# A change to a kernel

A Trainium2 kernel in raw Bass. Each change is traced through the code before it is run; then its result is given, and at the end why.

## The inputs

From the reference program:

~~~python
kernel_name = 'mk_seq_preln_d2_jaxref_r4_1a75cc'
~~~

The reference program's inputs, by name, type and shape:

~~~text
L0_attn_x: float32 [2, 1024, 1024]
L0_attn_wq: float32 [1024, 1024]
L0_attn_wk: float32 [1024, 256]
L0_attn_wv: float32 [1024, 256]
L0_attn_wo: float32 [1024, 1024]
L0_ffn_W_res: float32 [16, 1024]
L0_ffn_W_pre: float32 [4, 1024]
L0_ffn_W_post: float32 [4, 1024]
L0_ffn_H_res_base: float32 [4, 4]
L0_ffn_H_pre_base: float32 [4]
L0_ffn_H_post_base: float32 [4]
L0_ffn_gate: float32 [1]
L0_ffn_W_branch: float32 [256, 256]
L1_attn_Wq: float32 [1024, 1024]
L1_attn_Wk: float32 [1024, 256]
L1_attn_Wv: float32 [1024, 256]
L1_attn_Wo: float32 [1024, 1024]
L1_ffn_W_base: float32 [1024, 1024]
L1_ffn_b_base: float32 [1024]
L1_ffn_W_gate: float32 [8, 1024]
L1_ffn_W_thr: float32 [1024]
L1_ffn_b_thr: float32 [1]
L1_ffn_A_w: float32 [8, 16, 1024]
L1_ffn_B_w: float32 [8, 1024, 16]
~~~

## The kernel

This version passes the check below. Parts that the changes do not touch are left out, as marked.

~~~python
from contextlib import ExitStack, contextmanager
import numpy as np
import concourse.bass as bass
from concourse import mybir
F32 = mybir.dt.float32
F32R = mybir.dt.float32r
BF16 = mybir.dt.bfloat16
ALU = mybir.AluOpType
ACT = mybir.ActivationFunctionType
AX = mybir.AxisListType
P = 128
B, S, D = 2, 1024, 1024
# ... lines 13 to 16 left out
HD = 32
NG = 8
GH = 4
BANK = 512
# ... lines 21 to 29 left out
UNITS = [(qc, ki) for qc in range(NQC) for ki in range(4 * qc + 4)]
NU = len(UNITS)
DIAGONAL = [e for e, (qc, ki) in enumerate(UNITS) if ki >= 4 * qc]
CHUNK_END = [e for e, (qc, ki) in enumerate(UNITS) if ki == 4 * qc + 3]
def unit_offset(e):
    qc, ki = UNITS[e]
    return max(0, ki * P - qc * BANK)
def score_uses():
    out = []
    for qt in range(ST_):
        for kc in range(qt // 4 + 1):
            n = min(BANK, (qt + 1) * P - kc * BANK)
            m = BANK // n if BANK % n == 0 else 1
            for h in range(0, GH, m):
                out.append((qt, kc, n, tuple(range(h, h + m)), kc == qt // 4))
    return out
USES = score_uses()
SECOND_HALF = [qt for qt, *_ in USES].index(ST_ // 2)
# ... lines 48 to 55 left out
    after = {step: [] for unit in steps for step in unit}
# ... lines 57 to 83 left out
            after[steps[i][0]] += [("XS", i)]
            after[steps[i][2]] += [("XN", i)]
            after[steps[i + 2][1]] += [("XT", i)]
            after[steps[i + 2][2]] += [("XC", i)] + [("XL", i + NX_AHEAD)] * (i + NX_AHEAD < ST_)
        first = [("XL", i) for i in range(NX_AHEAD)]
        for i in range(PIECES):
            after[steps[10][i * 3 // PIECES]] += [("P", "next", i)]
    order = [("ST", 0, 0), ("ST", 0, 1)] + ([("HI", 1), ("LO", 1), ("RS", 1)] if full_s else []) + first
    for unit in steps:
        for step in unit:
            order += [step] + after[step]
    return order + [("NORM", 1)]
def prologue():
    order = []
    for p in range(6):
        for c in range(2):
            for i in range(PIECES):
                order += [("P", p, c, i)]
        if p in VALUES:
            order += [("VT", p, 0), ("VT", p, 1)]
    out, k, n = [], 0, 0
    for step in order:
        out.append(step)
        if step[0] == "P" and (4, 0) <= step[1:3] <= (5, 0):
            n += 1
            while k * S_STEPS < n * len(USES) and k < len(USES):
                out.append(("S", k))
                k += 1
            if n == S_STEPS:
                out.append(("MT", 0))
    assert k == len(USES)
    return out[PIECES:]
S_STEPS = 3 * PIECES - 5
VALUES = (3, 4)
LO_ORDER = (0, 1, 2, 5)
def bank_plan(order, spare=()):
    last, plan, n, held = {}, {}, 0, None
    for step in order:
        what = step[0]
        if what == "P" and step[-1] == 0:
            held = spare[len([k for k in plan if k[0] == "P"]) % len(spare)] if spare else \
                min((0, 1), key=lambda x: last.get(x, -1))
            plan[step[:-1]] = [None, held, last.get(held, -1)]
        if what == "P" and step[-1] == PIECES - 1:
            plan[step[:-1]][0] = n
            last[held], held = n, None
            n += 1
        if what in ("S", "MT", "VT"):
            bank = min((x for x in (0, 1) if x != held), key=lambda x: last.get(x, -1))
            plan[step] = [n, bank, last.get(bank, -1)]
            last[bank] = n
            n += 1
    return plan, n
def attention(nc, sem, layer, x_in, wqkv, cos_in, sin_in, swap, oT_d):
    kT_d = nc.dram_tensor(f"kT_{layer}", (2, B, NG * HD, S), F32, kind="Internal").ap()
    q_d = nc.dram_tensor(f"q_{layer}", (2, 2, P, S), F32, kind="Internal").ap()
    m_d = nc.dram_tensor(f"rowmax_{layer}", (2, GH * ST_, P), F32, kind="Internal").ap()
    scale = 1.0 / float(np.sqrt(np.float32(HD)))
    s = {n: sem(f"a{layer}_{n}") for n in (
        "const", "table", *(f"xf{i}" for i in range(NX_BUF)), *(f"xl{i}" for i in range(NX_AHEAD)), "stats", "pow", "z_ready", "zT_ready", "zT_hi", "zT_evac",
# ... lines 144 to 150 stand in the diff
    stacked, k_stacked = [[s[f"qs{i}{c}"] for c in range(2)] for i in range(2)], (s["ks0"], s["ks1"])
    QS, KS = 3 * 16, 3 * 16
    ZT0, W0, SH0, R0, E0, PV0, AC0, N0, ST0, DMA0 = 4, 2, 1, 4, 2, 2, 2, 1, 2, 16
    pro, body, body6, body7 = prologue(), iteration(), iteration(proj=False), iteration(False, False)
    ahead7 = iteration(False, False, True)
    plan_pro, U_PRO = bank_plan(pro, spare=(2, 3, 4, 5))
    plan = {id(order): bank_plan(order)[0] for order in (body, body6, body7, ahead7)}
    U_IT, U_IT6 = bank_plan(body)[1], bank_plan(body6)[1]
    U_BATCH = U_PRO + 6 * U_IT + U_IT6 + 1
    RB = 20
    with ExitStack() as ctx:
        def sb(name, shape, dt=F32):
            return ctx.enter_context(nc.sbuf_tensor(f"a{layer}_{name}", shape, dt))
        ident = sb("ident", [P, P])
        edge = sb("edge", [P, BANK], BF16)
        ones = sb("ones", [P, HD])
        nhalf = sb("nhalf", [P, 1])
        cos = sb("cos", [P, S])
        sin = sb("sin", [P, S])
        xin = [sb(f"xin{i}", [P, D]) for i in range(2)]
        stat = [sb(f"stat{i}", [P, 2, 6]) for i in range(2)]
        mv = [sb(f"mv{i}", [P, 4]) for i in range(2)]
        xT = [sb(f"xT_{n}", [P, KC, S], F32R) for n in ("hi", "lo")]
        wraw = [sb(f"wraw{i}", [P, KC, P]) for i in range(2)]
        w = [[sb(f"w_{n}{i}", [P, KC, P], F32R) for n in ("hi", "lo")] for i in range(2)]
        rot = [sb(f"rot{i}", [P, BANK]) for i in range(2)]
        swp = [sb(f"swp{i}", [P, BANK]) for i in range(2)]
        stg = [sb(f"stg_{n}", [P, S], F32R) for n in ("hi", "lo")]
        qst = [sb(f"qst{i}", [P, GH, S], F32R) for i in range(2)]
        kst = [sb(f"kst{i}", [P, S], F32R) for i in range(2)]
        vT = sb("vT", [P, S])
        vall = sb("vall", [P, ST_, NG * HD])
        vg = [sb(f"vg{i}", [P, ST_, HD]) for i in range(2)]
        prob = [sb(f"prob{i}", [P, GH, BANK]) for i in range(2)]
        mx = sb("mx", [P, 2, GH * ST_])
        mT = sb("mT", [GH * ST_, P])
        pvs = sb("pvs", [P, BANK])
        dens = sb("dens", [P, BANK])
        oT = [sb(f"oT{i}", [P, BANK]) for i in range(2)]
        pst = ctx.enter_context(nc.psum_tensor(f"a{layer}_pst", [P, 2, 2, BANK], F32))
        psh = ctx.enter_context(nc.psum_tensor(f"a{layer}_psh", [P, 2, BANK], F32))
        ppv = ctx.enter_context(nc.psum_tensor(f"a{layer}_ppv", [P, BANK], F32))
        pden = ctx.enter_context(nc.psum_tensor(f"a{layer}_pden", [P, BANK], F32))
        xbuf = [x[:, :] for x in xin] + [p[:, 2 * i:2 * i + 2, :].rearrange("p h n -> p (h n)")
                                         for p in prob for i in range(2)]
        x_next = [x[:, :] for x in xin] + [vT[:, :], wraw[0][:, :, :].rearrange("p k n -> p (k n)")]
        mx_hq = [mx[:, i, :].rearrange("p (h q) -> p h q", q=ST_) for i in range(2)]
        block = ctx.enter_context(nc.Block())
        def bank(i):
            return psh[:, i, :] if i < 2 else pst[:, (i - 2) // 2, i % 2, :]
        def pst_banks(k, half):
            return pst[:, k % 2, half, :]
        def psh_banks(k, half):
            return psh[:, half, :]
        def batches(eng, batch):
            with eng.Fori(0, B - 1) as b:
                batch(b, False)
            batch(B - 1, True)
        def over_groups(b, eng, group, last):
            u0 = 1 + b * U_BATCH + U_PRO
            with eng.Fori(0, NG // 2 - 1) as j:
                for par in range(2):
                    group(body, b, j * 2 + par, j, par, u0 + (j * 2 + par) * U_IT)
            group(body6, b, NG - 2, NG // 2 - 1, 0, u0 + 6 * U_IT)
            group(body7 if last else ahead7, b, NG - 1, NG // 2 - 1, 1, u0 + 6 * U_IT + U_IT6)
        @block.sync
        def _(sp):
            def load_w(n, chunk, par):
                sp.wait_ge(s["w_ready"], n + 1)
                sp.dma_start(wraw[par][:, :, :], wqkv[chunk]).then_inc(w_loaded[par], 16)
            def store_k(b, p):
                sp.wait_ge(s["q_lo"], b * RB + 2 * p + 2)
                for part in range(2):
                    sp.dma_start(kT_d[part, ds(b, 1), p * P:(p + 1) * P, :].rearrange("o p n -> p (o n)"),
                                 stg[part][:, :].bitcast(F32)).then_inc(s["k_out"], 16)
            def stack_queries(u, par, c):
                cols = slice(c * BANK, (c + 1) * BANK)
                for part in range(2):
                    sp.dma_start(q_d[par, part, :, cols], stg[part][:, cols].bitcast(F32)).then_inc(s["q_out"], 16)
                sp.wait_ge(s["q_out"], (u + 1) * 32)
                for row, part in enumerate((0, 1, 0)):
                    sp.dma_start(qst[par][row * HD:(row + 1) * HD, :, cols].bitcast(F32),
                                 q_d[par, part, :, cols].rearrange("(h p) n -> p h n", p=HD))\
                        .then_inc(stacked[par][c], 16)
            def stack_keys(b, g, par):
                for row, part in enumerate((0, 0, 1)):
                    src = kT_d[part, ds(b, 1), ds(g * HD, HD), :].rearrange("o p n -> p (o n)")
                    sp.dma_start(kst[par][row * HD:(row + 1) * HD, :].bitcast(F32), src).then_inc(k_stacked[par], 16)
            def row_max(b, g, par):
                n = b * NG + g
# ... lines 241 to 247 stand in the diff
                sp.dma_start(oT_d[ds(g, 1), :, ds(b * ST_ + qc * 4, 4), :].rearrange("o p t n -> p (o t) n"),
                             oT[qc][:, :].rearrange("p (t n) -> p t n", n=P)).then_inc(o_stored[qc], 16)
            def group(order, b, g, gh, par, u):
                n = b * NG + g
                for what, k, *_ in order:
                    if what == "WL":
                        load_w(b * N_WCHUNK + g + 8, g + 8, par)
                    if what == "RS" and k == 0:
                        sp.wait_ge(s["st_ready"], ST0 + (n * NU + CHUNK_END[0]) * 2 + 2)
                        sp.wait_ge(s["q_lo"], b * RB + 4 + (g + 2) * 2 + 1)
                        stack_queries(b * 2 * NG + (g + 2) * 2, par, 0)
                    if what == "RK":
                        sp.wait_ge(s["st_ready"], ST0 + n * 2 * NU + 2 * NU)
                        sp.sem_inc(s["sp_turn"], 1)
                        stack_keys(b, g + 2, par)
                    if what == "RS" and k == 1:
                        sp.wait_ge(s["q_lo"], b * RB + 4 + (g + 1) * 2 + 2)
                        stack_queries(b * 2 * NG + (g + 1) * 2 + 1, 1 - par, 1)
                    if what == "MT":
                        row_max(b, g + 1, 1 - par)
                    if what == "NORM":
                        store_o(b, g, k)
                    if what == "XL":
                        if k == 0:
                            sp.wait_ge(s["w_ready"], W0 + (b + 1) * N_WCHUNK + 1)
                            sp.sem_inc(s["sp_turn"], 1)
                        if k >= NX_AHEAD:
                            sp.wait_ge(s["zT_ready"], ZT0 + ((b + 1) * ST_ + k - NX_AHEAD) * 2 + 2)
                            sp.sem_inc(s["sp_turn"], 1)
                        sp.dma_start(x_next[k % NX_AHEAD], x_in[ds((b + 1) * S + k * P, P), :])\
                            .then_inc(x_loaded[k % NX_AHEAD], 16)
            for credited in (s["m_out"], *o_stored):
                sp.sem_inc(credited, DMA0)
            for k in range(ST_):
                if k == NX_BUF:
                    load_w(0, 0, 0)
                    sp.dma_start(cos[:, :], cos_in).then_inc(s["table"], 16)
                    sp.dma_start(sin[:, :], sin_in).then_inc(s["table"], 16)
                    load_w(1, 1, 1)
                if k >= NX_BUF:
                    sp.wait_ge(s["zT_ready"], ZT0 + (k - NX_BUF) * 2 + 2)
                sp.dma_start(xbuf[k % NX_BUF], x_in[k * P:(k + 1) * P, :]).then_inc(x_first[k % NX_BUF], 16)
            def batch(b, last):
                sp.wait_ge(s["zT_ready"], ZT0 + (b + 1) * 2 * ST_)
                sp.sem_inc(s["sp_turn"], 1)
                for p in range(2, 8):
                    load_w(b * N_WCHUNK + p, p, p % 2)
                    if p in (2, 3):
                        store_k(b, p - 2)
                    if p in (4, 7):
                        g = p // 7
                        sp.wait_ge(s["k_out"], b * 64 + 64)
                        sp.sem_inc(s["sp_turn"], 1)
                        sp.wait_ge(s["st_ready"], ST0 + b * NG * 2 * NU)
                        sp.sem_inc(s["sp_turn"], 1)
                        if g == 1:
                            row_max(b, 0, 0)
                        stack_keys(b, g, g)
                        for c in range(2 - g):
                            sp.wait_ge(s["q_lo"], b * RB + 4 + 2 * g + c + 1)
                            stack_queries(b * 2 * NG + g * 2 + c, g, c)
                over_groups(b, sp, group, last)
            batches(sp, batch)
            for qc in range(NQC):
                sp.wait_ge(o_stored[qc], DMA0 + 16 * B * NG)
            for par in range(2):
                sp.wait_ge(w_loaded[par], 16 * (B * N_WCHUNK // 2 + 1))
        @block.gpsimd
        def _(pool):
            def reciprocal_deviation(tile, k):
                pool.wait_ge(s["stats"], tile + 1)
                pool.tensor_tensor(mv[k % 2][:, 3:4], mv[k % 2][:, 2:3], nhalf[:, :], ALU.pow).then_inc(s["pow"], 1)
            def copy_v(b, g, par):
                pool.sem_inc(s["pool_turn"], 1)
                pool.tensor_copy(vg[par][:, :, :], vall[:, :, ds(g * HD, HD)]).then_inc(s["vg_ready"], 1)
            def group(order, b, g, gh, par, u):
                n = b * NG + g
                for what, e, *half in order:
                    if what == "ST" and half == [1] and e in DIAGONAL:
                        off = unit_offset(e)
                        pool.wait_ge(s["exp_done"], E0 + (n * NU + e) * 2 + 2)
                        pool.sem_inc(s["pool_turn"], 1)
                        blk = prob[e % 2][:, :, off:off + P]
                        pool.affine_select(out=blk, in_=blk, compare_op=ALU.is_ge, fill=0.0, base=0,
                                           pattern=[[0, GH], [1, P]], channel_multiplier=-1)\
                            .then_inc(s["mask_done"], 1)
                    if what == "XS":
                        reciprocal_deviation((b + 1) * ST_ + e, e)
                if order is body:
                    pool.wait_ge(s["pv_done"], PV0 + n * NU + NU)
                    copy_v(b, g + 2, par)
            pool.memset(ident[:, :], 0.0)
            pool.memset(edge[:, :], 0.0)
# ... lines 341 to 349 stand in the diff
                               base=0, pattern=[[-1, P]], channel_multiplier=1)
# ... lines 351 to 356 stand in the diff
                copy_v(b, 1, 1)
                over_groups(b, pool, group, last)
            batches(pool, batch)
        @block.scalar
        def _(act):
            def w_hi(n, half_n, par):
                act.wait_ge(w_loaded[par], half_n * 16 + 16)
                act.wait_ge(s["roped"], 2 * n + 2)
                act.activation(w[par][0][:, :, :], wraw[par][:, :, :], ACT.Copy).then_inc(s["w_hi"], 1)
            def xT_hi(tile, k, banks):
                for half in range(2):
                    act.wait_ge(s["zT_ready"], ZT0 + tile * 2 + half + 1)
                    act.activation(xT[0][:, 4 * half:4 * half + 4, k * P:(k + 1) * P],
                                   banks(k, half).rearrange("p (k n) -> p k n", n=P), ACT.Copy).then_inc(s["zT_hi"], 1)
            def part_hi(n, c):
                act.wait_ge(s["roped"], R0 + 2 * n + c + 1)
                act.activation(stg[0][:, c * BANK:(c + 1) * BANK], rot[c][:, :], ACT.Copy).then_inc(s["q_hi"], 1)
            def group(order, b, g, gh, par, u):
                n = b * NG + g
                for what, k, *part in order:
                    if what == "ST":
                        off = unit_offset(k)
                        half = part[0]
                        if half == 0:
                            act.wait_ge(s["pv_done"], n * NU + k + 1)
                        act.wait_ge(s["st_ready"], ST0 + (n * NU + k) * 2 + half + 1)
                        act.activation(prob[k % 2][:, 2 * half:2 * half + 2, off:], pst[:, half, :, off:],
                                       ACT.Exp, scale=scale).then_inc(s["exp_done"], 1)
                    if what == "PV" and part == [1] and k in CHUNK_END:
                        q = n * 2 + CHUNK_END.index(k)
                        act.wait_ge(s["pv_done"], PV0 + n * NU + k + 1)
                        act.wait_ge(s["norm_done"], q + 1)
                        act.copy(pvs[:, :], ppv[:, :]).then_inc(s["acc_copied"], 1)
                        act.copy(dens[:, :], pden[:, :]).then_inc(s["acc_copied"], 1)
                    if what == "WS":
                        w_hi(b * N_WCHUNK + g + 7, b * 6 + gh + 3 + par, 1 - par)
                    if what == "XC":
                        xT_hi((b + 1) * ST_ + k, k, psh_banks)
                    if what == "HI" and k == 0:
                        act.wait_ge(stacked[1 - par][0], (b * 4 + gh + par + 1) * QS)
                        part_hi(b * N_WCHUNK + g + 6, 0)
                    if what == "HI" and k == 1:
                        act.wait_ge(stacked[par][1], (b * 4 + gh + 1) * QS)
                        part_hi(b * N_WCHUNK + g + 5, 1)
            act.drain().then_inc(s["exp_done"], E0)
            act.drain().then_inc(s["acc_copied"], AC0)
            for k in range(ST_):
                xT_hi(k, k, pst_banks)
                if k == 1:
                    w_hi(0, 0, 0)
            def batch(b, last):
                for p in range(6):
                    w_hi(b * N_WCHUNK + p + 1, b * 6 + (p + 1) // 2, (p + 1) % 2)
                    if p == 1:
                        act.wait_ge(s["k_out"], b * 64 + 32)
                    if p == 2:
                        act.wait_ge(s["k_out"], b * 64 + 64)
                    if p == 5:
                        act.wait_ge(stacked[0][0], (b * 4 + 1) * QS)
# ... lines 416 to 421 left out
        def _(dve):
# ... lines 423 to 435 left out
                dve.wait_ge(s["pow"], tile + 1)
                dve.tensor_scalar(buf, buf, mv[k % 2][:, 0:1], mv[k % 2][:, 3:4], ALU.subtract, ALU.mult)\
                    .then_inc(s["z_ready"], 1)
            def xT_lo(tile, k, banks):
                for half in range(2):
                    dve.wait_ge(s["zT_hi"], tile * 2 + half + 1)
                    at = (slice(None), slice(4 * half, 4 * half + 4), slice(k * P, (k + 1) * P))
                    dve.tensor_tensor(xT[1][at], banks(k, half).rearrange("p (k n) -> p k n", n=P),
                                      xT[0][at].bitcast(F32), ALU.subtract).then_inc(s["zT_evac"], 1)
            def rotate(u, at, c):
                dve.drain()
                dve.wait_ge(s["sh_ready"], u + 1)
                dve.tensor_tensor(rot[c][:, :], bank(at), cos[:, c * BANK:(c + 1) * BANK], ALU.mult)
                dve.stream_shuffle(swp[c][:, :], bank(at), swap).then_inc(s["sh_free"], 1)
# ... lines 450 to 458 left out
            def maximum(u, at, k):
                qt, kc, n, heads, last = USES[k]
                m = len(heads)
                dve.wait_ge(s["sh_ready"], u + 1)
                if last:
                    dve.sem_inc(s["dve_turn"], 1)
                    for i, h in enumerate(heads):
                        scores = psh[:, at, i * n:(i + 1) * n]
                        part = dve.tensor_tensor_reduce(scores, scores, edge[:, BANK - n:], 1.0, 2 * MASKED,
                                                        ALU.add, ALU.max, mx_hq[kc][:, h, qt:qt + 1])
                else:
                    part = dve.tensor_reduce(mx_hq[kc][:, heads[0]:heads[0] + m, qt],
                                             psh[:, at, 0:m * n].rearrange("p (m n) -> p m n", n=n), AX.X, ALU.max)
                part.then_inc(s["sh_free"], 1)
            def max_rows(u, at):
# ... lines 474 to 476 left out
                dve.tensor_copy(mT[:, :], psh[0:GH * ST_, at, 0:P]).then_inc(s["sh_free"], 1)
                dve.drain().then_inc(s["mT_ready"], 1)
            def group(order, b, g, gh, par, u):
                n = b * NG + g
                for step in order:
                    what, k = step[:2]
                    if what == "P" and step[-1] == PIECES - 1:
                        i, at, _ = plan[id(order)][step[:-1]]
                        rotate(u + i, at, 0 if k == "next" else k)
                    if what == "S":
                        i, at, _ = plan[id(order)][step]
                        maximum(u + i, at, k)
                    if what == "MT":
                        i, at, _ = plan[id(order)][step]
                        dve.drain()
                        dve.wait_ge(s["m_out"], DMA0 + (n + 1) * 16)
                        max_rows(u + i, at)
# ... lines 494 to 530 left out
            def batch(b, last):
                w_lo(b * N_WCHUNK + 1, 1)
                for step in pro:
                    what, p = step[:2]
                    if what == "P":
                        c, piece = step[2:]
                        if piece < PIECES - 1:
                            continue
                        i, at, _ = plan_pro[step[:-1]]
                        u = 1 + b * U_BATCH + i
                        if c == 0:
                            w_lo(b * N_WCHUNK + p + 1, (p + 1) % 2)
                        if p in VALUES:
                            dve.wait_ge(s["sh_ready"], u + 1)
                            dve.tensor_copy(vT[:, c * BANK:(c + 1) * BANK], bank(at)).then_inc(s["sh_free"], 1)
                            dve.drain().then_inc(s["roped"], 1)
                        else:
                            rotate(u, at, c)
                        if c == 1 and p not in VALUES:
                            for h in range(2 if p < 5 else 1):
                                part_lo(b * RB + 2 * LO_ORDER.index(p) + h, h)
                    if what == "VT":
                        i, at, _ = plan_pro[step]
                        c = step[2]
                        dve.wait_ge(s["sh_ready"], 1 + b * U_BATCH + i + 1)
                        dve.tensor_copy(vall[:, 4 * c:4 * c + 4, (p - VALUES[0]) * P:(p - VALUES[0] + 1) * P],
                                        bank(at).rearrange("p (k n) -> p k n", n=P)).then_inc(s["sh_free"], 1)
                        dve.drain().then_inc(s["v_ready"], 1)
                    if what == "S":
                        i, at, _ = plan_pro[step]
                        maximum(1 + b * U_BATCH + i, at, p)
                    if what == "MT":
                        i, at, _ = plan_pro[step]
                        dve.drain()
                        dve.wait_ge(s["m_out"], DMA0 + b * NG * 16)
                        max_rows(1 + b * U_BATCH + i, at)
                over_groups(b, dve, group, last)
            batches(dve, batch)
        @block.tensor
        def _(pe):
            def project(n, u, where, par, c, piece):
                _, at, prev = where
                if piece == 0:
                    pe.wait_ge(s["w_ready"], W0 + n + 1)
                    pe.wait_ge(s["sh_free"], SH0 + u + prev + 1)
                passes = [(k, a, x) for k in range(KC) for a, x in ((0, 0), (0, 1), (1, 0))]
                step = len(passes) // PIECES
                for i in range(piece * step, (piece + 1) * step):
                    k, a, x = passes[i]
                    mm = pe.matmul(bank(at), w[par][a][:, k, :], xT[x][:, k, c * BANK:(c + 1) * BANK],
                                   start=(i == 0), stop=(i == len(passes) - 1))
                if piece == PIECES - 1:
                    mm.then_inc(s["sh_ready"], 1)
            def x_transposes(tile, k, buf, banks, n_banks):
                pe.wait_ge(s["z_ready"], tile + 1)
                for half in range(2):
                    pe.wait_ge(s["zT_evac"], ZT0 + tile * 2 + half + 1 - n_banks)
                    for i in range(4):
                        tr = pe.transpose(banks(k, half)[:, i * P:(i + 1) * P],
                                          buf[:, (4 * half + i) * P:(4 * half + i + 1) * P], ident[:, :])
                    tr.then_inc(s["zT_ready"], 1)
            def row_scores(u, where, par, k):
                _, at, prev = where
# ... lines 594 to 601 stand in the diff
                _, at, prev = where
                pe.wait_ge(s["mx_ready"], n + 1)
                pe.wait_ge(s["sh_free"], SH0 + u + prev + 1)
                pe.transpose(psh[0:GH * ST_, at, 0:P], mx[:, 0, :], ident[:, :]).then_inc(s["sh_ready"], 1)
            def group(order, b, g, gh, par, u):
                n = b * NG + g
                for step in order:
                    what, k = step[:2]
                    if what == "XT":
                        if k == 0:
                            pe.wait_ge(s["sh_free"], SH0 + u)
                            pe.sem_inc(s["pe_turn"], 1)
                        x_transposes((b + 1) * ST_ + k, k, x_next[k % NX_AHEAD], psh_banks, 2)
                    if what == "P" and k == "next":
                        if step[-1] == 0:
                            pe.wait_ge(s["zT_evac"], ZT0 + (b + 2) * 2 * ST_)
                            pe.sem_inc(s["pe_turn"], 1)
                        project((b + 1) * N_WCHUNK, u, plan[id(order)][step[:-1]], 0, 0, step[-1])
                    elif what == "P":
                        project(b * N_WCHUNK + g + 6, u, plan[id(order)][step[:-1]], par, k, step[-1])
                    if what == "S":
                        if k == 0:
                            pe.wait_ge(k_stacked[1 - par], (b * 4 + gh + par + 1) * KS)
                        if k in (0, SECOND_HALF):
                            pe.wait_ge(stacked[1 - par][int(k > 0)], (b * 4 + gh + par + 1) * QS)
                        row_scores(u, plan[id(order)][step], 1 - par, k)
                    if what == "MT":
                        transpose_max(n + 1, u, plan[id(order)][step])
                    if what == "ST":
                        qc, ki = UNITS[k]
                        half = step[2]
                        off = min(unit_offset(k), BANK // 2)
                        if k == 0 and half == 0:
# ... lines 635 to 642 stand in the diff
                        qc, ki = UNITS[k]
                        off = unit_offset(k)
                        part = step[2]
                        if part == 0:
                            if k == 0:
                                pe.wait_ge(s["vg_ready"], n + 1)
                            if k in DIAGONAL:
                                pe.wait_ge(s["mask_done"], n * len(DIAGONAL) + DIAGONAL.index(k) + 1)
                            else:
                                pe.wait_ge(s["exp_done"], E0 + (n * NU + k) * 2 + 2)
                            if ki == 0:
                                pe.wait_ge(s["acc_copied"], (n * 2 + qc) * 2 + 2)
                        acc, lhs = ((ppv, vg[par][:, ki, :]), (pden, ones[:, :]))[part]
                        for h in range(GH):
                            mm = pe.matmul(acc[h * HD:(h + 1) * HD, off:], lhs, prob[k % 2][:, h, off:],
                                           start=(ki == 0), stop=(ki == 4 * qc + 3), skip_group_check=True)
                        if part == 1:
                            mm.then_inc(s["pv_done"], 1)
            pe.wait_ge(s["const"], 1)
            pe.sem_inc(s["zT_ready"], ZT0)
            pe.sem_inc(s["pv_done"], PV0)
            pe.sem_inc(s["st_ready"], ST0)
            for k in range(ST_):
                x_transposes(k, k, xbuf[k % NX_BUF], pst_banks, 4)
                if k >= ST_ // 2:
                    if k == ST_ // 2:
                        pe.wait_ge(s["zT_evac"], ZT0 + ST_)
                    for i in range(2 * PIECES // ST_):
                        project(0, 0, (0, 0, -1), 0, 0, (k - ST_ // 2) * 2 * PIECES // ST_ + i)
            def batch(b, last):
# ... lines 673 to 678 stand in the diff
                    u = 1 + b * U_BATCH
                    if what == "P":
                        project(b * N_WCHUNK + p, u, plan_pro[step[:-1]], p % 2, step[2], step[3])
                    if what == "VT":
                        _, at, prev = plan_pro[step]
                        c = step[2]
                        if c == 0:
                            pe.wait_ge(s["roped"], R0 + (b * N_WCHUNK + p) * 2 + 2)
                        pe.wait_ge(s["sh_free"], SH0 + u + prev + 1)
                        for k in range(4):
                            tr = pe.transpose(psh[:, at, k * P:(k + 1) * P],
                                              vT[:, (4 * c + k) * P:(4 * c + k + 1) * P], ident[:, :])
                        tr.then_inc(s["sh_ready"], 1)
                    if what == "S":
                        if p == 0:
                            pe.wait_ge(k_stacked[0], (b * 4 + 1) * KS)
                        if p in (0, SECOND_HALF):
                            pe.wait_ge(stacked[0][int(p > 0)], (b * 4 + 1) * QS)
                        row_scores(u, plan_pro[step], 0, p)
                    if what == "MT":
                        transpose_max(b * NG, u, plan_pro[step])
                pe.wait_ge(s["sh_free"], SH0 + 1 + b * U_BATCH + U_PRO)
                pe.sem_inc(s["pe_turn"], 1)
                over_groups(b, pe, group, last)
            batches(pe, batch)
def output_projection(nc, sem, layer, oT_d, wo, x_in, x_out):
    s = {n: sem(f"o{layer}_{n}") for n in (
        *(f"wl{k}" for k in range(KC)), "w_hi", "w_lo", "ol0", "ol1", "o_hi", "o_lo", "x0", "x1", "mm", "sum", "st0", "st1")}
    w_loaded, o_loaded, x_loaded, stored = ([s[f"wl{k}"] for k in range(KC)], (s["ol0"], s["ol1"]), (s["x0"], s["x1"]),
                                            (s["st0"], s["st1"]))
    M0, L0, S0, DMA0 = 8, 2, 4, 16
    TURNS = NT // 4
    with ExitStack() as ctx:
        def sb(name, shape, dt=F32):
            return ctx.enter_context(nc.sbuf_tensor(f"o{layer}_{name}", shape, dt))
        wraw = [sb(f"wraw{k}", [P, D]) for k in range(KC)]
        w = [sb(f"w_{n}", [P, KC, D], F32R) for n in ("hi", "lo")]
        oraw = [sb(f"oraw{i}", [P, NG, 2 * P]) for i in range(2)]
        o = [[sb(f"o_{n}{i}", [P, NG, 2 * P], F32R) for n in ("hi", "lo")] for i in range(2)]
        xres = [sb(f"xres{i}", [P, D]) for i in range(2)]
        pout = ctx.enter_context(nc.psum_tensor(f"o{layer}_pout", [P, 2, 2, BANK], F32))
        block = ctx.enter_context(nc.Block())
        @block.sync
        def _(sp):
            def load_w(k):
                sp.dma_start(wraw[k][:, :], wo[k * P:(k + 1) * P, :]).then_inc(w_loaded[k], 16)
            def load_o(i, par):
                sp.wait_ge(s["o_lo"], i + 1)
                sp.dma_start(oraw[par][:, :, :].rearrange("p g (t n) -> p g t n", n=P),
                             oT_d[:, :, ds(i * 2, 2), :].rearrange("g p t n -> p g t n")).then_inc(o_loaded[par], 16)
            for i in range(2):
                sp.sem_inc(stored[i], DMA0)
            load_w(0)
            load_o(0, 0)
            for k in range(1, KC):
                load_w(k)
            load_o(1, 1)
            def turn(j, more):
                for q in range(4):
                    sp.wait_ge(stored[q % 2], DMA0 + (j * 2 + q // 2) * 16)
                    sp.dma_start(xres[q % 2][:, :], x_in[ds((j * 4 + q) * P, P), :]).then_inc(x_loaded[q % 2], 16)
                    if q % 2 == 1:
                        sp.wait_ge(s["sum"], S0 + (j * 4 + q) * 2)
                        sp.dma_start(x_out[ds((j * 4 + q - 1) * P, P), :], xres[0][:, :]).then_inc(stored[0], 16)
                        if more:
                            load_o(j * 2 + 2 + q // 2, q // 2)
                        sp.wait_ge(s["sum"], S0 + (j * 4 + q) * 2 + 2)
                        sp.dma_start(x_out[ds((j * 4 + q) * P, P), :], xres[1][:, :]).then_inc(stored[1], 16)
            with sp.Fori(0, TURNS - 1) as j:
                turn(j, True)
            turn(TURNS - 1, False)
            for i in range(2):
                sp.wait_ge(stored[i], DMA0 + 16 * NT // 2)
        @block.scalar
        def _(act):
            def o_hi(i, i_half, par):
                act.wait_ge(o_loaded[par], i_half * 16 + 16)
                act.wait_ge(s["mm"], M0 - 4 + i * 4)
# ... lines 757 to 767 left out
        def _(dve):
# ... lines 769 to 780 left out
            def turn(j, more):
                for q in range(4):
# ... lines 783 to 787 left out
                    for half in range(2):
                        cols = slice(half * BANK, (half + 1) * BANK)
                        dve.wait_ge(s["mm"], M0 + (j * 4 + q) * 2 + half + 1)
# ... lines 791 to 796 left out
        def _(pe):
            pe.sem_inc(s["mm"], M0)
            def turn(j, first=False):
                for q in range(4):
# ... lines 801 to 808 left out
                    for products in groups:
                        pe.wait_ge(s["sum"], (j * 4 + q) * 2 + products[-1][1] + 1)
                        for i, (k, half, a, x) in enumerate(products):
                            if len(groups) == 1 and i % 6 == 0:
                                pe.wait_ge(s["w_lo"], k + 1)
                            mm = pe.matmul(pout[:, q % 2, half, :], o[par][a][:, k, (q % 2) * P:(q % 2 + 1) * P],
# ... lines 815 to 817 left out
                            if k == KC - 1 and a == 1:
                                mm.then_inc(s["mm"], 1)
# ... lines 820 to 822 left out
NS = 4
C = D // NS
NL = NS * NS + 2 * NS
SINKHORN_ITERS = 50
TAU = 0.1
def mixing_layer(nc, sem, oT_d, wo, x_in, w24, base24, gate, w_branch, x_out):
    s = {n: sem(f"h_{n}") for n in (
        "const", "small", *(f"wl{k}" for k in range(KC)), "w_hi", "w_lo", "ol0", "ol1", "o_hi", "o_lo", "x0", "x1", "mm", "sum",
# ... lines 831 to 836 left out
    with ExitStack() as ctx:
        def sb(name, shape, dt=F32):
            return ctx.enter_context(nc.sbuf_tensor(f"h_{name}", shape, dt))
# ... lines 840 to 867 left out
        pout = ctx.enter_context(nc.psum_tensor("h_pout", [P, 2, BANK], F32))
        pz = ctx.enter_context(nc.psum_tensor("h_pz", [P, 2, BANK], F32))
        plg = ctx.enter_context(nc.psum_tensor("h_plg", [P, 2, BANK], F32))
        ppre = ctx.enter_context(nc.psum_tensor("h_ppre", [P, BANK], F32))
        py = ctx.enter_context(nc.psum_tensor("h_py", [P, BANK], F32))
# ... lines 873 to 888 left out
        def _(sp):
# ... lines 890 to 898 left out
            for i in range(2):
                sp.sem_inc(x_loaded[i], DMA0)
# ... lines 901 to 934 left out
        def _(act):
            def o_hi(t, j, par):
                act.wait_ge(o_loaded[par], j * 16 + 16)
                act.wait_ge(s["mm"], 2 * t + 2)
# ... lines 939 to 978 left out
            act.wait_ge(s["mm"], M0 + 2 * NT)
# ... lines 980 to 1006 left out
        def _(dve):
# ... lines 1008 to 1020 left out
            def turn(t, j, par, first, last):
# ... lines 1022 to 1024 left out
                for half in range(2):
                    cols = x[:, ds(t, 1), half * BANK:(half + 1) * BANK].rearrange("p o n -> p (o n)")
                    dve.wait_ge(s["mm"], M0 + 2 * t + half + 1)
# ... lines 1028 to 1128 left out
        def _(pe):
            def project(t, par):
                pe.wait_ge(s["o_lo"], L0 + t + 1)
                for half in range(2):
                    pe.wait_ge(s["sum"], 2 * t + half + 1)
                    passes = [(k, a, b) for k in range(KC) for a, b in ((0, 0), (0, 1), (1, 0))]
                    for i, (k, a, b) in enumerate(passes):
                        mm = pe.matmul(pout[:, half, :], o[:, par, a, k, :], w[:, b, k, half * BANK:(half + 1) * BANK],
                                       start=(i == 0), stop=(i == len(passes) - 1))
                    mm.then_inc(s["mm"], 1)
# ... lines 1139 to 1146 left out
            def logits(t, par):
                pe.wait_ge(s["read"], t + 1)
                pe.wait_ge(s["zT"], ZT0 + 2 * t + 2)
                for k in range(KC):
                    mm = pe.matmul(plg[:, par, 0:NL], zT[par][:, k, :], w24_sb[:, k, :],
                                   start=(k == 0), stop=(k == KC - 1))
                mm.then_inc(s["logit"], 1)
            pe.wait_ge(s["const"], 1)
            pe.sem_inc(s["mm"], M0)
            pe.sem_inc(s["zT_ready"], ZR0)
            pe.sem_inc(s["logit"], LG0)
            pe.sem_inc(s["pre_ready"], PR0)
            pe.sem_inc(s["y_ready"], YR0)
            pe.sem_inc(s["mix"], MI0)
            pe.wait_ge(s["o_lo"], L0 + 1)
            for k in range(KC):
                pe.wait_ge(s["w_lo"], k + 1)
                for half in range(2):
                    for i, (a, b) in enumerate(((0, 0), (0, 1), (1, 0))):
                        mm = pe.matmul(pout[:, half, :], o[:, 0, a, k, :], w[:, b, k, half * BANK:(half + 1) * BANK],
                                       start=(k == 0 and i == 0), stop=(k == KC - 1 and i == 2),
                                       skip_group_check=True)
                    if k == KC - 1:
                        mm.then_inc(s["mm"], 1)
# ... lines 1171 to 1182 left out
            with pe.Fori(0, NT) as t:
# ... lines 1184 to 1186 left out
                for c in range(C // P):
                    for n in range(NS):
                        mm = pe.matmul(ppre[:, c * P:(c + 1) * P], z[0][:, n * C + c * P:n * C + (c + 1) * P],
                                       dg[0][:, n, :], start=(n == 0), stop=(n == NS - 1))
                mm.then_inc(s["pre_ready"], 1)
                pe.wait_ge(s["y"], t + 1)
                pe.wait_ge(s["preT"], PT0 + t + 1)
                for k in range(C // P):
                    mm = pe.matmul(py[:, 0:C], preT[:, k, :], wb[:, k, :], start=(k == 0), stop=(k == C // P - 1))
                mm.then_inc(s["y_ready"], 1)
            pe.wait_ge(s["y"], Y0 + NT)
            with pe.Fori(0, NT // 2) as j:
                for par in range(2):
                    t = j * 2 + par
                    pe.wait_ge(s["mixed"], t + 1)
                    for i in range(HALF):
                        for n in range(NS + 1):
# ... lines 1204 to 1207 left out
                            mm = pe.matmul(pout[:, par, i * C:(i + 1) * C], dg[par][:, i * (NS + 1) + n, :], rhs,
                                           start=(n == 0), stop=(n == NS), skip_group_check=True)
                    mm.then_inc(s["mix"], 1)
NE, NR = 8, 16
ER = NE * NR
NX = 256
# ... lines 1214 to 1216 left out
def expert_ffn(nc, sem, x_in, w_base, w_small, w_b, bias, b_thr, x_out):
# ... lines 1218 to 1225 left out
    with ExitStack() as ctx:
        def sb(name, shape, dt=F32):
            return ctx.enter_context(nc.sbuf_tensor(f"e_{name}", shape, dt))
# ... lines 1229 to 1248 left out
        pex = ctx.enter_context(nc.psum_tensor("e_pex", [P, 2, BANK], F32))
        pout = ctx.enter_context(nc.psum_tensor("e_pout", [P, 2, 2, BANK], F32))
# ... lines 1251 to 1262 left out
        def _(sp):
# ... lines 1264 to 1269 left out
            for q in range(4):
                sp.sem_inc(stored[q], DMA0)
# ... lines 1272 to 1298 left out
                pool.tensor_tensor(mv[par][:, 3:4], mv[par][:, 2:3], nhalf[:, :], ALU.pow).then_inc(s["pow"], 1)
# ... lines 1300 to 1428 left out
        def _(pe):
# ... lines 1430 to 1438 left out
            def products(t, par, last=False, first=False):
# ... lines 1440 to 1444 left out
                for k in range(KC):
                    for a, b in THREE:
                        mm = pe.matmul(pex[:, par, 0:NX], zT[par][a][:, k, :], wsmall[b][:, k, :],
                                       start=(n == 0), stop=(n == 3 * KC - 1))
                        n += 1
                mm.then_inc(s["ex"], 1)
# ... lines 1451 to 1468 left out
                for half in range(2):
                    for n, (a, b) in enumerate(THREE):
                        mm = pe.matmul(pout[:, par, half, :], hwT[a][:, :], wexp[b][:, half * BANK:(half + 1) * BANK],
                                       start=False, stop=(n == 2))
                    mm.then_inc(s["out"], 1)
            pe.wait_ge(s["const"], 1)
            pe.sem_inc(s["zT_ready"], ZR0)
# ... lines 1476 to 1555 left out
~~~

## The check

Each version is built for the chip and then run in the instruction-level simulator with its race detector on. The run must end, and the outputs must be finite and agree with the reference within bounds. A version can fail by a data race, a semaphore race, a deadlock, NaN or inf, wrong values, a read of memory that it has not written, or a refusal by the build. The simulator fills memory that was never written with NaN and refuses most reads of bytes that still belong to an earlier tile.

## Change 1, to the kernel above

~~~diff
--- before.py
+++ after.py
@@ -144,7 +144,7 @@
         "wl0", "wl1", "w_hi", "w_ready", "sh_ready", "sh_free", "roped", "q_hi", "q_lo", "v_ready",
         "k_out", "q_out", "qs00", "qs01", "qs10", "qs11", "ks0", "ks1", "mx_ready", "mT_ready", "m_out", "mr0", "mr1", "st_ready",
         "exp_done", "mask_done", "pv_done", "acc_copied", "norm_done", "vg_ready", "os0", "os1",
-        "pool_turn", "dve_turn", "sp_turn", "pe_turn")}
+        "padded", "pool_turn", "dve_turn", "sp_turn", "pe_turn")}
     x_first, x_loaded = [s[f"xf{i}"] for i in range(NX_BUF)], [s[f"xl{i}"] for i in range(NX_AHEAD)]
     w_loaded = (s["wl0"], s["wl1"])
     max_row, o_stored = (s["mr0"], s["mr1"]), (s["os0"], s["os1"])
@@ -241,7 +241,7 @@
                 sp.wait_ge(s["mT_ready"], n + 1)
                 sp.dma_start(m_d[par], mT[:, :]).then_inc(s["m_out"], 16)
                 sp.wait_ge(s["m_out"], DMA0 + n * 16 + 16)
-                sp.dma_start(qst[par][96:97, :, :].rearrange("o h n -> o (h n)").bitcast(F32),
+                sp.dma_start(qst[par][P - 1:P, :, :].rearrange("o h n -> o (h n)").bitcast(F32),
                              m_d[par].rearrange("a (o n) -> o (a n)", o=1)).then_inc(max_row[par], 16)
             def store_o(b, g, qc):
                 sp.wait_ge(s["norm_done"], N0 + (b * NG + g) * 2 + qc + 1)
@@ -341,9 +341,6 @@
             pool.memset(ones[:, :], 1.0)
             pool.memset(nhalf[:, :], -0.5)
             pool.drain()
-            for i in range(2):
-                pool.memset(kst[i][96:97, :].bitcast(F32), -1.0)
-            pool.drain()
             pool.affine_select(out=ident[:, :], in_=ident[:, :], compare_op=ALU.not_equal, fill=1.0, base=0,
                                pattern=[[-1, P]], channel_multiplier=1)
             pool.affine_select(out=edge[:, BANK - P:], in_=edge[:, BANK - P:], compare_op=ALU.is_ge, fill=MASKED,
@@ -351,6 +348,13 @@
             pool.drain().then_inc(s["const"], 1)
             for k in range(ST_):
                 reciprocal_deviation(k, k)
+            for i in range(2):
+                pool.memset(kst[i][96:P, :].bitcast(F32), -1.0)
+                pool.memset(qst[i][96:P - 1, :, :].bitcast(F32), 0.0)
+            pool.drain()
+            for i in range(2):
+                pool.memset(kst[i][96:P - 1, :].bitcast(F32), 0.0)
+            pool.drain().then_inc(s["padded"], 1)
             def batch(b, last):
                 pool.wait_ge(s["v_ready"], b * 4 + 4)
                 copy_v(b, 0, 0)
@@ -594,8 +598,8 @@
                 qt, kc, n, heads, _ = USES[k]
                 pe.wait_ge(s["sh_free"], SH0 + u + prev + 1)
                 for i, h in enumerate(heads):
-                    mm = pe.matmul(psh[:, at, i * n:(i + 1) * n], qst[par][0:96, h, qt * P:(qt + 1) * P],
-                                   kst[par][0:96, kc * BANK:kc * BANK + n], start=True, stop=True,
+                    mm = pe.matmul(psh[:, at, i * n:(i + 1) * n], qst[par][0:P - 1, h, qt * P:(qt + 1) * P],
+                                   kst[par][0:P - 1, kc * BANK:kc * BANK + n], start=True, stop=True,
                                    skip_group_check=True)
                 mm.then_inc(s["sh_ready"], 1)
             def transpose_max(n, u, where):
@@ -635,8 +639,8 @@
                             pe.wait_ge(max_row[par], (b * 4 + gh + 1) * 16)
                         pe.wait_ge(s["exp_done"], (n * NU + k) * 2 + half + 1)
                         for hh in range(2):
-                            mm = pe.matmul(pst[:, half, hh, off:], kst[par][0:97, ki * P:(ki + 1) * P],
-                                           qst[par][0:97, 2 * half + hh, qc * BANK + off:(qc + 1) * BANK],
+                            mm = pe.matmul(pst[:, half, hh, off:], kst[par][:, ki * P:(ki + 1) * P],
+                                           qst[par][:, 2 * half + hh, qc * BANK + off:(qc + 1) * BANK],
                                            start=True, stop=True)
                         mm.then_inc(s["st_ready"], 1)
                     if what == "PV":
@@ -673,6 +677,8 @@
                 pe.wait_ge(s["exp_done"], E0 + b * NG * NU * 2)
                 pe.sem_inc(s["pe_turn"], 1)
                 pe.wait_ge(s["zT_evac"], ZT0 + (b + 1) * 2 * ST_)
+                pe.sem_inc(s["pe_turn"], 1)
+                pe.wait_ge(s["padded"], 1)
                 pe.sem_inc(s["pe_turn"], 1)
                 for step in pro:
                     what, p = step[:2]
~~~

### Trace

**1. The hunks in order.**
- Hunk 1 adds the semaphore `padded`.
- Hunk 2 moves the DMA in `row_max` from `qst[par][96:97]` to `qst[par][127:128]`; the increment of `max_row[par]` by 16 stays.
- Hunk 3 removes the memset of `kst[i][96:97]` to -1.0 and one `pool.drain()`. No wait goes with it.
- Hunk 4 adds Pool memsets after the eight `reciprocal_deviation` calls: `kst[i][96:128]` to -1.0 and `qst[i][96:127]` to 0.0, a drain, `kst[i][96:127]` to 0.0, then `pool.drain().then_inc(s["padded"], 1)`.
- Hunk 5 widens the `row_scores` contraction from partitions 0:96 to 0:127, output in `psh`.
- Hunk 6 widens the ST matmuls from 0:97 to 0:128, output in `pst`.
- Hunk 7 adds `pe.sem_inc(s["pe_turn"], 1)` and `pe.wait_ge(s["padded"], 1)` in the PE `batch`.

**2. Who writes each partition of `kst` and `qst`?** `stack_keys` writes `kst[par][row * HD:(row + 1) * HD, :]` for rows 0, 1, 2, which is partitions 0 to 95. `stack_queries` writes the same partitions of `qst[par]`. After hunk 4, `kst` holds 0.0 in partitions 96 to 126 and -1.0 in partition 127. `qst` holds 0.0 in partitions 96 to 126, over all four heads and 1024 columns. Partition 127 of `qst[par]` is written only by `row_max`. No printed line writes partitions 96 to 126 again, so the padding holds for batch 0 and batch 1.

**3. Do the Pool memsets overlap without order?** `kst[i][96:127]` is written twice, first -1.0 and then 0.0. The Trainium skill, "GPSIMD Engine Reference", warns that consecutive Pool instructions are no barrier between the Q7 cores. The `pool.drain()` between the two loops separates the writes. Within the first loop the four memsets go to four different tensors. Within the second, two different tensors. The final drain carries the increment, so `padded` reaching 1 means every fill is complete.

The removed block took one drain with it. The `pool.drain()` after the memsets of `ident`, `edge`, `ones` and `nhalf` remains, and it still stands before both `affine_select` lines.

**4. Do the memsets race with the DMAs on the Sync queue?** SP never waits on `padded`. The question is whether any DMA touches the filled bytes. `stack_keys` and `stack_queries` end at partition 95. `row_max` writes partition 127 of `qst`, and `qst[i][96:P - 1, :, :]` stops at 126. Partition 127 of `kst` has no DMA writer. The ranges are disjoint in every pair. The DMA to partition 127 is also later by a chain: `mT_ready` follows `max_rows`, which waits on `sh_ready` from `transpose_max`, which PE issues after its `padded` wait.

**5. Is every new PE read ordered after the fill?** In PE's `batch`, `pe.wait_ge(s["padded"], 1)` precedes `for step in pro`, where the first `row_scores(u, plan_pro[step], 0, p)` stands. `over_groups` and all ST matmuls come later on the same queue. PE work before `batches` is `x_transposes` and `project`, which read `xbuf`, `ident`, `w` and `xT` only. For b = 0 the wait passes when the count goes from 0 to 1. For b = 1 the count is still 1 and the wait passes at once. One increment exists and nothing clears it in the printed lines, so only that increment can meet the wait.

**6. Can the new wait close a cycle?** Pool reaches the increment after `reciprocal_deviation(k, k)` for k = 0 to 7, whose waits are `stats` at 1 to 8. Those depend on loads of x tiles 0 to 7. The loads at k ≥ `NX_BUF` wait on `zT_ready`, which PE raises in the loop `for k in range(ST_)` before `batches`. Nothing behind PE's new wait feeds them. The lines that increment `stats` are left out. Pool's next wait, `v_ready` at 4, comes after the increment and needs PE's prologue, which the increment has already released.

The added `pe.sem_inc(s["pe_turn"], 1)` sits between the `zT_evac` wait and the `padded` wait. No printed line waits on `pe_turn`, so its larger count moves no threshold.

**7. `row_scores` at 127 partitions: does it read the maximum row?** `0:P - 1` is partitions 0 to 126. At USES[0], qt = 0 and n = 128, so four heads fill `psh[:, at, 0:512]`. The operands are `qst[0][0:127, h, 0:128]` and `kst[0][0:127, 0:128]`. At this point partition 127 of `qst[0]` has not been written and holds NaN, but it lies outside the slice. Partitions 96 to 126 add 0.0 × 0.0. For the last use, qt = 7, kc = 1, n = 512, the key columns are 512:1024, inside the fill. In a middle group, `row_max(b, g + 1, 1 - par)` writes partition 127 of the buffer that `row_scores` reads, again outside 0:127. The scores equal the 96-row scores.

**8. ST matmuls at 128 partitions.** For b = 0, g = 0, k = 0: `pe.wait_ge(max_row[par], (b * 4 + gh + 1) * 16)` asks for 16 on `mr0`, given by `row_max(b, 0, 0)`. For g = 3, par = 1, gh = 1, the wait is 32 on `mr1`: groups 1 and 3. For b = 1, g = 7, gh = 3 it is 128: four odd groups per batch, eight DMAs of 16. The DMA covers all 4096 elements of partition 127: `m_d[par]` is 32 × 128 = 4096, and `GH * S` = 4096. The sum is rows 0 to 95, plus zeros, plus (-1.0) × max, the same value as before.

Does the next `row_max` overwrite partition 127 while ST matmuls read it? Group g reads `qst[par]` and writes the row of `qst[1 - par]`. The readers of that row were group g − 1's ST matmuls, earlier on PE than `transpose_max(n + 1, ...)`. The Trainium skill, "TensorE: Matmul & The Clock Gate", states that matmuls start and end in program order, so the `sh_ready` increment on the transpose covers them.

**9. Operand legality.** All six memsets start at partition 96, the start of a 32-partition group, and cover 32 or 31 partitions, ending at or before 127. The two-pass fill keeps any compute instruction from starting at partition 127. Only a DMA addresses that partition alone, through dim 0. Both matmul operands start at partition 0, which matches row tile position 0, and the contraction of 127 or 128 fits the 128-row array. Outputs keep their shapes, at most 512 columns in one bank. The Trainium skill does not say whether float32r restricts an odd contraction count; the page on SBUF requires only element-aligned starts, and these hold. No SBUF or PSUM space is added; one semaphore is.

**10. Weighing.** No fault follows from the printed lines. Every newly read byte has a writer, the writer is ordered before the read, and the arithmetic is unchanged. The riskiest new access is the read of `kst[par][0:P - 1]` and `qst[par][0:P - 1]` in the first `row_scores`, closed by `pe.wait_ge(s["padded"], 1)` against `pool.drain().then_inc(s["padded"], 1)`. The residual risk is a build objection to the 127-partition float32r matmul or the 31-partition memset. The version is expected to pass.

Verdict before the run: it passes the check (chance of passing: 80 in 100).

### Result

The version failed with a data race.

~~~text
RaceCondition: Serialization hazard (Pool instruction with Q7 core 6 writing SBUF partitions 96-111 then Pool instruction with Q7 core 0 writing SBUF partitions 96-111): the earlier instruction is Pool instruction #19 and engine Pool is only synchronized with Pool instructions through #17 when the current instruction issues; two Q7 cores both reading, or both writing, the same 16 SBUF partitions at the same time can corrupt data and hang the Pool engine (seen on trn2 hardware). Make the Pool engine wait for the earlier instruction's completion before it issues the current one.
Earlier instruction:
I-693 :  PL TensorTensor wait:S[a0_stats]>=8 out=[dt.float32@a0_mv1_set+3:[[4, 128], [1, 1]]] in=[dt.float32@a0_mv1_set+2:[[4, 128], [1, 1]], dt.float32@a0_nhalf_set:[[1, 128], [1, 1]]] op=AluOpType.pow  update:S[a0_pow]++1
Current instruction:
I-694 :  PL Memset out=[dt.float32@a0_kst0_set+98304:[[1024, 32], [1, 1024]]] mode=Const constant=3212836864 
~~~

## Trying a fix

The message names two Pool instructions. I-693 is Pool instruction #19, the `ALU.pow` of `reciprocal_deviation(7, 7)`, which writes `mv[1][:, 3:4]` from partition 0, so core 6 serves partitions 96-111. I-694 is the first added memset, `kst[0][96:P, :]`. Its operand starts at partition 96, so core 0 serves the same 16 partitions. Pool is synchronized only through #17, and nothing between the two waits for #19. Different tensors do not help, because the hazard is over partitions. The removed block had a `pool.drain()` on each side; hunk 4 moved its memset behind the pow loop without the leading one. With the fills behind the pow loop, a repair must complete the pows before the start partition changes. One drain before the first fill loop does so; the later drains already cover the change back to partition 0.

~~~diff
--- before.py
+++ after.py
@@ -349,4 +349,5 @@
             for k in range(ST_):
                 reciprocal_deviation(k, k)
+            pool.drain()
             for i in range(2):
                 pool.memset(kst[i][96:P, :].bitcast(F32), -1.0)
~~~

The drain completes instruction #19 before any memset from partition 96 issues, as the passing kernel did between its full-height memsets and `kst[i][96:97]`. All six fills share start 96, so each core keeps its partitions, and the `padded` drain stands before `copy_v`. The drain needs no semaphore and no other engine's progress, so it closes no cycle. The remaining risk is a second fault hidden so far, in the 127-row matmuls or the padded operands; the trace gives no sign of one. Chance of passing: 88 in 100.

The patched version passed the check.

The run confirms that one `pool.drain()` between the pow loop and the fills removes the reported hazard, and that the 127- and 128-partition matmuls build and agree with the reference; it was not run on a chip. The drain cures the fault: instruction #19 completes first. It gives up only the overlap of pows still unfinished with the first memset. `pool.wait_ge(s["pow"], ST_)` at the same place would also supply the order, by the printed increments, but was not run.

## Why change 1 failed

The deciding rule comes from the message: two different Q7 cores must not both read, or both write, the same 16 partitions at once, whatever the tensors. The Trainium skill, "GPSIMD Engine Reference", agrees that consecutive Pool instructions are no barrier. Before the change, the memset at partition 96 stood between two `pool.drain()` lines. The message reports corruption and hangs seen on trn2.

The trace in hindsight. Step 3 went wrong. It cited the warning about consecutive Pool instructions, then tested only the memsets against each other, with "the four memsets go to four different tensors" as a ground. It treated shared bytes as the only way in which Pool instructions conflict. It never examined the instruction before the first new memset; step 6 visited `reciprocal_deviation` only for deadlock.

Step 1's "No wait goes with it" and step 3's check of the `affine_select` lines asked what the removal left behind, not which fence the moved memset lost.

Step 10's "No fault follows from the printed lines" is false. Its choice of the first `row_scores` read as "the riskiest new access" is wrong too, and its list of residual risks leaves the first new memset out. The two risks it does list, the 127-partition matmul and the 31-partition memset, stand in the patched version, which was built and passed. The counts in step 8 (16, 32, 128, 4096) hold.

To carry over. When a Pool compute instruction is added or moved, check it against the Pool instructions before and after it, whatever its start partition. Where one of them writes the same 16 partitions (or, by the message, reads where it reads) through a different core, because the start partitions differ, a drain or completion wait must separate the two, even if the tensors differ. The cores are counted from the operand's start partition, as the two core numbers in the message bear out. For a moved instruction, list the drains that fenced it in its old place.
